# A change to a kernel

A Trainium2 kernel in raw Bass. Each change is traced through the code before it is run; then its result is given, and at the end why.

## The inputs

From the reference program:

~~~python
kernel_name = 'mk_adaln_attn_ffn_d1_seqx_r8_74b6df'
~~~

The reference program's inputs, by name, type and shape:

~~~text
x: float32 [8, 128, 512]
itok_B_14_62: int32 [8]
itok_B_3_7: int32 [8]
L0_cond_W: float32 [512, 512]
L0_cond_b: float32 [512]
L0_cond_lora_A: float32 [64, 512, 16]
L0_cond_lora_B: float32 [64, 512, 16]
L0_attn_Wq: float32 [512, 512]
L0_attn_Wkv: float32 [512, 256]
L0_attn_Wo: float32 [512, 512]
L0_attn_bo: float32 [512]
L0_cond2_A: float32 [8, 512, 16]
L0_cond2_B: float32 [8, 16, 512]
L0_ffn_A: float32 [64, 16, 512]
L0_ffn_B: float32 [64, 512, 16]
L0_ffn_Wr: float32 [64, 512]
~~~

## The kernel

This version passes the check below. Parts that the changes do not touch are left out, as marked.

~~~python
from contextlib import ExitStack
import concourse.bass as bass
from concourse import mybir
F32 = mybir.dt.float32
F32R = mybir.dt.float32r
BF16 = mybir.dt.bfloat16
I32 = mybir.dt.int32
ALU = mybir.AluOpType
ACT = mybir.ActivationFunctionType
AX_X = mybir.AxisListType.X
P = 128
def adaln_attn_ffn_kernel(nc, x, cond_ids, cond2_ids, W, b, lora_A, lora_B, Wq, Wkv, Wo, bo,
                          cond2_A, cond2_B, ffn_A, ffn_B, Wr, out):
    NBATCH, T, D = x.shape
    NPAIR = NBATCH // 2
    R = lora_A.shape[2]
    NLORA, NCOND2 = lora_A.shape[0], cond2_A.shape[0]
    KV = Wkv.shape[1]
    H, G, HD = 32, 8, 16
    REP = H // G
    C = D // P
    K, RF, _ = ffn_A.shape
    NI = K * RF // P
    NH = K * RF
    TOP8 = 2
    SCALE = float(HD) ** -0.5
    LORA_SCALE, FFN_SCALE = 2.0, 2.0
    FAR = -3.0e38
    assert T == P and NBATCH * R == P and G * HD == P and C == REP == 4 and 2 * K == P
    with ExitStack() as ctx:
        def sb(name, shape, dt=F32):
            return ctx.enter_context(nc.sbuf_tensor(name, shape, dt))
        def sem(name):
            return ctx.enter_context(nc.semaphore(name))
        def sems(name):
            return [sem(f"{name}{s}") for s in range(2)]
        ident = sb("ident", [P, P])
# ... lines 38 to 61 left out
        QKN = G // 2 * REP * P
        QX = [wf_flat[:, s * QKN:(s + 1) * QKN].rearrange("p (j n) -> p j n", j=G // 2) for s in range(2)]
        KX = [wf_flat[:, 2 * QKN + s * G * P:2 * QKN + (s + 1) * G * P].rearrange("p (j t) -> p j t", j=G)
# ... lines 65 to 73 left out
        w_sb = big[:, 0:C * D].rearrange("p (c n) -> p c n", c=C)
        wq_sb = big[:, C * D:2 * C * D].rearrange("p (c n) -> p c n", c=C)
        wkv_sb = big[:, 2 * C * D:2 * C * D + C * KV].rearrange("p (c n) -> p c n", c=C)
# ... lines 77 to 79 left out
        PT = [big[:, s * G * 4 * P:(s + 1) * G * 4 * P].rearrange("p (g n) -> p g n", g=G) for s in range(2)]
# ... lines 81 to 90 left out
        ids = sb("ids", [1, 2, NBATCH], I32)
        ca_sb = sb("ca_sb", [P, C, NBATCH * R])
        cb_sb = sb("cb_sb", [P, D])
# ... lines 94 to 97 left out
        cbT = sb("cbT", [P, C, P])
# ... lines 99 to 108 left out
        q_dram = nc.dram_tensor("q_dram", [2, NBATCH, P, REP * P], F32, kind="Internal").ap()
        k_dram = nc.dram_tensor("k_dram", [2, G, P, 2, P], F32, kind="Internal").ap()
# ... lines 111 to 116 left out
        X = [ctx.enter_context(nc.psum_tensor(f"X{s}", [P, 1024], F32)) for s in range(2)]
        CX = [ctx.enter_context(nc.psum_tensor(f"CX{s}", [P, 512], F32)) for s in range(2)]
        DN = [ctx.enter_context(nc.psum_tensor(f"DN{s}", [P, 512], F32)) for s in range(2)]
        bank = [X[0][:, 0:512], X[0][:, 512:1024], X[1][:, 0:512], X[1][:, 512:1024],
                CX[0][:, :], CX[1][:, :], DN[0][:, :], DN[1][:, :]]
        NB = len(bank)
        consts = sem("consts")
        pool_step = sem("pool_step")
# ... lines 125 to 127 left out
        ids_in = sem("ids_in")
        w_in = [sem(f"w_in{c}") for c in range(C)]
# ... lines 130 to 133 left out
        ca_in, cb_in = sem("ca_in"), sem("cb_in")
# ... lines 135 to 139 left out
        fb_ready = sem("fb_ready")
        pre_high = sem("pre_high")
        pre_ps = sem("pre_ps")
        pre_out = [sem("pre_dve"), sem("pre_act")]
# ... lines 144 to 148 left out
        kT_ps, khigh_ready, klow_ready, k_stored = sem("kT_ps"), sem("khigh_ready"), sem("klow_ready"), sem("k_stored")
        q_ps, qhigh_ready, qlow_ready, q_stored = sem("q_ps"), sem("qhigh_ready"), sem("qlow_ready"), sem("q_stored")
        qk_in, vpad_ready = sems("qk_in"), sems("vpad_ready")
# ... lines 152 to 160 left out
        o_ps, xb_ready, fin_ready, stored = sems("o_ps"), sems("xb_ready"), sems("fin_ready"), sems("stored")
        jobs = [("fold", n, part) for n in range(C + 1) for part in ("q", "kv")]
        jobs += [("bias_row", 0, "q"), ("bias_row", 0, "kv"), ("cbT", 0, ""), ("bias_col", 0, ""), ("bz", 0, "")]
        NFIRST = len(jobs)
        jobs += [("woT", r, "") for r in range(REP)] + [("faT", i, "") for i in range(NI)] + [("wrT", 0, "")]
        NLAST = len(jobs)
        jobs += [("wob", 0, "")] + [("mm", n, "") for n in range(3)]
        at = {job: j for j, job in enumerate(jobs)}
        SPLIT = ("fold", "cbT", "wob", "mm")
        by_act = [job[0] not in SPLIT and j % 2 == 1 for j, job in enumerate(jobs)]
        def finished(n):
            return n - sum(by_act[:n]), sum(by_act[:n])
        def wait_jobs(eng, n):
            eng.wait_ge(pre_out[0], finished(n)[0])
            if finished(n)[1]:
                eng.wait_ge(pre_out[1], finished(n)[1])
        def bank_number(j):
            if j < 2 * (C + 1):
                return j % NB
            if j < NFIRST:
                return (j + 2) % NB
            if j < NLAST:
                return (j - NFIRST + 2) % NB
            return 4 + (j - NLAST) % 2
        def job_bank(j):
            return bank[bank_number(j)]
        def jobs_before_bank(j):
            return max([k + 1 for k in range(j) if bank_number(k) == bank_number(j)] or [0])
        def job_io(job):
            kind, n, part = job
            o = job_bank(at[job])
            if kind == "fold" and part == "q":
                return (o.rearrange("p (g r d) -> p r g d", g=G, r=REP),
                        [wf[:, a, n, 0:D].rearrange("p (r g d) -> p r g d", r=REP, g=G) for a in range(2)])
            if kind == "fold":
                return (o[:, 0:KV].rearrange("p (g t d) -> p t g d", g=G, t=2),
                        [wf[:, a, n, D:D + KV].rearrange("p (t g d) -> p t g d", t=2, g=G) for a in range(2)])
            if kind == "bias_row" and part == "q":
                return (o.rearrange("p (g r d) -> p r g d", g=G, r=REP),
                        brow[:, 0:D].rearrange("p (r g d) -> p r g d", r=REP, g=G))
            if kind == "bias_row":
                return (o[:, 0:KV].rearrange("p (g t d) -> p t g d", g=G, t=2),
                        bkv_bc.rearrange("p (t g d) -> p t g d", t=2, g=G))
            if kind == "bias_col":
                return o[:, 0:REP], bq[:, :]
            if kind == "cbT":
                return o.rearrange("p (c n) -> p c n", c=C), [cbT_parts[:, a] for a in range(2)]
            if kind == "woT":
                return o.rearrange("p (c n) -> p c n", c=C), woT[:, :, n, :]
            if kind == "faT":
                return o.rearrange("p (c n) -> p c n", c=C), faT[:, :, n * P:(n + 1) * P]
            if kind == "wrT":
                return o[:, 0:C * K].rearrange("p (c n) -> p c n", c=C), faT[:, :, NH:NH + K]
            if kind == "wob":
                return o.rearrange("p (r n) -> p r n", r=REP), [wob_parts[:, a] for a in range(2)]
            if kind == "bz":
                return o[:, 0:1], bz[:, :]
            lo, hi = 512 * n, min(512 * n + 512, NH + K)
            return o[:, 0:hi - lo], [mm_parts[:, a, lo:hi] for a in range(2)]
        block = ctx.enter_context(nc.Block())
        @block.sync
        def _(sp):
            for c in range(C):
                sp.dma_start(w_sb[:, c, :], W.rearrange("(p c) n -> p c n", c=C)[:, c]).then_inc(w_in[c], 16)
                if c == 0:
                    sp.dma_start(ids[:, 0, :], cond_ids.rearrange("(a n) -> a n", a=1)).then_inc(ids_in, 16)
                    sp.dma_start(ids[:, 1, :], cond2_ids.rearrange("(a n) -> a n", a=1)).then_inc(ids_in, 16)
            sp.dma_start(b_sb[:, :], b.rearrange("(p c) -> p c", c=C)).then_inc(bias_in, 16)
            sp.dma_start(bo_sb[:, :], bo.rearrange("(p c) -> p c", c=C)).then_inc(bias_in, 16)
            for s in range(2):
                sp.dma_start(xs[s][:, :], x[s]).then_inc(x_in[s], 16)
            sp.wait_ge(ids_in, 32)
            with sp.Fori(0, NBATCH) as n:
                a = sp.value_load(ids[0:1, 0, bass.ds(n, 1)], min_val=0, max_val=NLORA - 1)
                sp.dma_start(la_sb[:, :, bass.ds(R * n, R)], lora_A[bass.ds(a, 1)].rearrange(
                    "a (p c) r -> p (a c) r", c=C)).then_inc(la_in, 16)
# ... lines 237 to 246 left out
            sp.dma_start(fb_raw[K:2 * K, 0:D * RF - 1], fbv[:, 1:D * RF]).then_inc(fb_in, 16)
            sp.wait_ge(pre_ps, at[("cbT", 0, "")] + 1)
            sp.dma_start(wr_sb, Wr).then_inc(wr_in, 16)
            sp.sem_inc(q_stored, 16)
            def store_q(i):
                sp.wait_ge(qlow_ready, i + 1)
                for a in range(2):
                    sp.dma_start(q_dram[a, bass.ds(2 * i, 2)].rearrange("n p f -> p n f"), q_parts[:, a, :, :].bitcast(F32))\
                      .then_inc(q_stored, 16)
            with sp.Fori(0, NPAIR - 1) as i:
                sp.wait_ge(xT_ps, 2 * i + 2)
                for s in range(2):
                    sp.dma_start(xs[s][:, :], x[bass.ds(2 * i + 2 + s, 1)].rearrange("a t n -> (a t) n"))\
                      .then_inc(x_in[s], 16)
                store_q(i)
            store_q(NPAIR - 1)
            sp.wait_ge(khigh_ready, 1)
            sp.dma_start(k_dram[0].rearrange("g p e t -> p g e t"), k_parts[0].bitcast(F32)).then_inc(k_stored, 16)
            sp.wait_ge(klow_ready, 1)
            sp.dma_start(k_dram[1].rearrange("g p e t -> p g e t"), k_parts[1].bitcast(F32)).then_inc(k_stored, 16)
            def load_qk(i, s):
                for a, (qa, ka) in enumerate(((0, 0), (0, 1), (1, 0))):
                    rows, n = slice(32 * a, 32 * a + 32), bass.ds(2 * i + s, 1)
                    sp.dma_start(QX[s][rows, :, :].bitcast(F32),
                                 q_dram[qa, n].rearrange("n (j x) f -> x (n j) f", x=32)).then_inc(qk_in[s], 16)
                    sp.dma_start(KX[s][rows, :, :].bitcast(F32).rearrange("x (j e) t -> x j (e t)", e=2),
                                 k_dram[ka, n].rearrange("n (j x) e t -> x (n j) (e t)", x=32)).then_inc(qk_in[s], 16)
            sp.wait_ge(q_stored, 32 * NPAIR + 16)
            sp.wait_ge(k_stored, 32)
            for s in range(2):
                load_qk(0, s)
            sp.wait_ge(kT_ps, 1)
            for s in range(2):
                sp.dma_start(xr[s], x[s]).then_inc(xr_in[s], 16)
            def store(i, s):
                sp.wait_ge(fin_ready[s], i + 1)
                sp.dma_start(out[bass.ds(2 * i + s, 1)].rearrange("a t n -> (a t) n"), fin[s][:, :])\
                  .then_inc(stored[s], 16)
            with sp.Fori(0, NPAIR - 1) as i:
                for s in range(2):
                    sp.wait_ge(st_ps[s], 4 * i + 4)
                    load_qk(i + 1, s)
                for s in range(2):
                    store(i, s)
                    sp.dma_start(xr[s], x[bass.ds(2 * i + 2 + s, 1)].rearrange("a t n -> (a t) n"))\
                      .then_inc(xr_in[s], 16)
            for s in range(2):
# ... lines 294 to 297 left out
        def _(pool):
            steps = [0]
            def then_wait(ins):
                steps[0] += 1
                ins.then_inc(pool_step, 1)
                pool.wait_ge(pool_step, steps[0])
            def band(t, low, high, pattern):
                then_wait(pool.memset(t, 1.0))
                then_wait(pool.affine_select(out=t, in_=t, compare_op=ALU.is_ge, fill=0.0, base=-low,
                                             pattern=[[-a, n] for a, n in pattern], channel_multiplier=1))
                then_wait(pool.affine_select(out=t, in_=t, compare_op=ALU.is_ge, fill=0.0, base=high,
                                             pattern=[[a, n] for a, n in pattern], channel_multiplier=-1))
            pool.wait_ge(ids_in, 32)
            with pool.Fori(0, NBATCH) as n:
                a = pool.value_load(ids[0:1, 0, bass.ds(n, 1)], min_val=0, max_val=NLORA - 1)
                pool.dma_start(lb_sb[:, :, bass.ds(R * n, R)], lora_B[bass.ds(a, 1)].rearrange(
                    "a (p c) r -> p (a c) r", c=C)).then_inc(lb_in, 16)
            band(ident[:, :], 0, 0, [(1, P)])
            then_wait(pool.tensor_copy(identb[:, :], ident[:, :]))
            band(own[:, :], 0, R - 1, [(R, NBATCH)])
            then_wait(pool.tensor_scalar(own2[:, :], own[:, :], LORA_SCALE, None, ALU.mult))
            then_wait(pool.memset(causal[:, :, :], 0.0))
            then_wait(pool.affine_select(out=causal[:, :, :], in_=causal[:, :, :], compare_op=ALU.is_ge,
# ... lines 321 to 327 left out
            pool.wait_ge(pool_step, steps[0] + 1)
            pool.memset(onespad[:, 0, 0:HD], 1.0)
            pool.memset(onespad[:, 1, HD:2 * HD], 1.0).then_inc(consts, 1)
            for n in range(NBATCH):
                a = pool.value_load(ids[0:1, 1, n:n + 1], min_val=0, max_val=NCOND2 - 1)
                pool.dma_start(cb_sb[R * n:R * (n + 1), :],
                               cond2_B[bass.ds(a, 1)].rearrange("a r n -> (a r) n")).then_inc(cb_in, 16)
            with pool.Fori(0, NBATCH) as n:
                a = pool.value_load(ids[0:1, 1, bass.ds(n, 1)], min_val=0, max_val=NCOND2 - 1)
                pool.dma_start(ca_sb[:, :, bass.ds(R * n, R)], cond2_A[bass.ds(a, 1)].rearrange(
                    "a (p c) r -> p (a c) r", c=C)).then_inc(ca_in, 16)
            pool.wait_ge(fb_in, 32)
# ... lines 340 to 343 left out
            for q in range(4):
                pool.wait_ge(fb_step, q + 1)
                last = pool.tensor_tensor(fb_low[:, 2 * q:2 * q + 2, :], fbv[:, 2 * q:2 * q + 2, :],
                                          fb_high[:, 2 * q:2 * q + 2, :].bitcast(F32), ALU.subtract)
            last.then_inc(fb_ready, 1)
            pool.wait_ge(wo_in, 16 * G)
            pool.tensor_copy(wo_high[:, :, :], wo_sb[:, :, :]).then_inc(fb_step, 1)
            pool.wait_ge(fb_step, 5)
            pool.tensor_tensor(wo_low, wo_sb[:, :, :], wo_high[:, :, :].bitcast(F32), ALU.subtract).then_inc(fb_ready, 1)
            def prepare(i):
                for s in range(2):
                    v = vn[:, bass.ds(2 * i + s, 1), :, :].rearrange("p n (l e) d -> p (n l) e d", e=2)
                    o = vpad[s][:, :, :].rearrange("p (l e) d -> p l e d", e=2)
                    pool.tensor_copy(o[:, :, 0, 0:HD], v[:, :, 0, :])
                    pool.tensor_copy(o[:, :, 1, HD:2 * HD], v[:, :, 1, :]).then_inc(vpad_ready[s], 1)
            def masks(i):
                for u in range(4):
                    for s in range(2):
                        pool.wait_ge(exp_ready[s], 4 * i + u + 1)
                        pool.sem_inc(pool_passed, 1)
                        pt = PT[s][:, 2 * u:2 * u + 2, :].rearrange("p g (r q) -> p (g r) q", q=P)
                        pool.affine_select(out=pt, in_=pt, compare_op=ALU.is_ge, fill=0.0, base=0,
                                           pattern=[[0, 2 * REP], [1, P]], channel_multiplier=-1)\
                            .then_inc(pm_ready[s], 1)
            def residual(i):
                for s in range(2):
                    pool.wait_ge(xr_in[s], 16 * i + 16)
                    pool.tensor_tensor(xr[s], xr[s], bo_bc, ALU.add).then_inc(xb_ready[s], 1)
            def context_low(i):
                pool.wait_ge(c_high[0], i + 1)
                pool.tensor_tensor(ctxT[:, 1, :, 0, :], c32[0].rearrange("p (r t) -> p r t", r=REP),
                                   ctxT[:, 0, :, 0, :].bitcast(F32), ALU.subtract).then_inc(ctx_ready[0], 1)
            pool.wait_ge(zeroed, 1)
            pool.wait_ge(bo_in, 16)
            pool.wait_ge(kT_ps, 1)
            pool.wait_ge(fb_ready, 2)
            for s in range(2):
                pool.tensor_copy(KX[s][96:96 + 2 * G], maxsel[96:96 + 2 * G, :].unsqueeze(2).broadcast_to([2 * G, G, P]))\
# ... lines 382 to 392 left out
            residual(NPAIR - 1)
        @block.scalar
        def _(act):
            for c in range(C):
                act.dma_start(wq_sb[:, c, :], Wq.rearrange("(p c) n -> p c n", c=C)[:, c]).then_inc(w_in[c], 16)
                act.dma_start(wkv_sb[:, c, :], Wkv.rearrange("(p c) n -> p c n", c=C)[:, c]).then_inc(w_in[c], 16)
            for c in range(C):
                act.wait_ge(w_in[c], 48)
                for parts, raw in ((w_parts, w_sb), (wq_parts, wq_sb), (wkv_parts, wkv_sb)):
                    last = act.activation(parts[:, 0, c], raw[:, c], ACT.Copy)
                last.then_inc(w_high, 1)
            act.wait_ge(bias_in, 32)
            act.activation(b_parts[:, 0], b_sb[:, :], ACT.Copy)
            act.wait_ge(lb_in, 16 * NBATCH)
            act.activation(lb_parts[:, 0], lb_sb, ACT.Copy).then_inc(ranks_high, 1)
            act.wait_ge(la_in, 16 * NBATCH)
            act.activation(la_parts[:, 0], la_sb, ACT.Copy).then_inc(ranks_high, 1)
            def act_jobs(first, end):
                for j in range(first, end):
                    src, dst = job_io(jobs[j])
                    if jobs[j][0] in SPLIT:
                        act.wait_ge(pre_ps, j + 1)
                        act.activation(dst[0], src, ACT.Copy).then_inc(pre_high, 1)
                    elif by_act[j]:
                        act.wait_ge(pre_ps, j + 1)
                        act.activation(dst, src, ACT.Copy).then_inc(pre_out[1], 1)
            act_jobs(0, NFIRST)
            wait_jobs(act, NFIRST)
            act.dma_start(bo_bc, bo.rearrange("(a n) -> a n", a=1).broadcast_to([P, D])).then_inc(bo_in, 16)
            def x_high(t, h):
                for s in range(2):
                    act.wait_ge(xT_ps, 2 * t + s + 1)
                    act.activation(xT[h][:, 0, :, s, :], X[1][:, s * 512:(s + 1) * 512].rearrange("p (c t) -> p c t", c=C),
                                   ACT.Copy).then_inc(xT_high, 1)
            def q_high(t):
                act.wait_ge(q_ps, t + 1)
                act.wait_ge(q_stored, 32 * t + 16)
                for r in range(REP):
                    act.activation(q_parts[:, 0, :, r * P:(r + 1) * P],
                                   X[0][:, 2 * r * P:2 * (r + 1) * P].rearrange("p (s t) -> p s t", s=2),
                                   ACT.Identity, bias=bq[:, r:r + 1]).then_inc(qhigh_ready, 1)
# ... lines 434 to 441 left out
            q_high(NPAIR - 1)
            act.wait_ge(kT_ps, 1)
            act.wait_ge(q_stored, 32 * NPAIR + 16)
            for e in range(2):
                last = act.activation(k_parts[0][:, :, e, :], X[0][:, :].rearrange("p (g t) -> p g t", g=G),
                                      ACT.Copy, scale=odd[:, e:e + 1])
            last.then_inc(khigh_ready, 1)
            act.wait_ge(fb_ready, 1)
            act_jobs(NFIRST, NLAST)
            act_jobs(NLAST, len(jobs))
            def maxima_turned(i):
                act.wait_ge(mT_ps[1], i + 1)
                for j in range(G // 2):
                    act.activation(QX[1][96:96 + 2 * G, j, :], DN[1][96:96 + 2 * G, :], ACT.Copy).then_inc(mT_ready[1], 1)
            def numerators(i):
                for u in range(4):
                    for s in range(2):
                        act.wait_ge(st_ps[s], 4 * i + u + 1)
                        act.activation(PT[s][:, 2 * u:2 * u + 2, :], X[s][:, :].rearrange(
                            "p (g n) -> p g n", g=2), ACT.Exp, scale=SCALE).then_inc(exp_ready[s], 1)
            def context_high(i):
                for s in range(2):
                    act.wait_ge(c_ready[s], i + 1)
                    act.activation(ctxT[:, 0, :, s, :], c32[s].rearrange("p (r t) -> p r t", r=REP), ACT.Copy)\
                       .then_inc(c_high[s], 1)
            def experts(i):
                for s in range(2):
                    act.wait_ge(topk[s], i + 1)
                    act.activation(ex[s], rs[s], ACT.Exp, bias=nmax[s][:, :]).then_inc(gexp[s], 1)
                for s in range(2):
                    act.wait_ge(hGT_ps[s], i + 1)
                    act.activation(hGT[s][:, 0], X[s][:, :].rearrange("p (i t) -> p i t", i=NI), ACT.Copy)\
                       .then_inc(hGT_high[s], 1)
# ... lines 475 to 484 left out
        def _(dve):
# ... lines 486 to 498 left out
            dve.tensor_tensor(la_parts[:, 1], la_sb, la_parts[:, 0].bitcast(F32), ALU.subtract).then_inc(ranks_low, 1)
            def dve_jobs(first, end):
                for j in range(first, end):
                    src, dst = job_io(jobs[j])
                    if jobs[j][0] in SPLIT:
                        dve.wait_ge(pre_high, sum(job[0] in SPLIT for job in jobs[:j + 1]))
                        if jobs[j][0] == "cbT":
                            dve.tensor_copy(cbT[:, :, :], src)
                        dve.tensor_tensor(dst[1], src, dst[0].bitcast(F32), ALU.subtract).then_inc(pre_out[0], 1)
                    elif not by_act[j]:
                        dve.wait_ge(pre_ps, j + 1)
                        dve.tensor_copy(dst, src).then_inc(pre_out[0], 1)
            dve_jobs(0, NFIRST)
            wait_jobs(dve, NFIRST)
            dve.wait_ge(consts, 1)
            dstep = sems("dstep")
            CHAIN = 9
            def x_low(t, h):
                for s in range(2):
                    dve.wait_ge(xT_high, 2 * t + s + 1)
                    dve.tensor_tensor(xT[h][:, 1, :, s, :], X[1][:, s * 512:(s + 1) * 512].rearrange("p (c t) -> p c t", c=C),
                                      xT[h][:, 0, :, s, :].bitcast(F32), ALU.subtract).then_inc(xT_ready, 1)
            def over_x(t, h, more=True):
                dve.wait_ge(u_ps, t + 1)
                for s in range(2):
                    last = dve.tensor_scalar(uT[:, 0, s, :], DN[0][:, s * P:(s + 1) * P],
                                             own2[:, bass.ds(2 * t + s, 1)], None, ALU.mult)
                last.then_inc(u_high, 1)
                dve.wait_ge(u_high, t + 1)
                for s in range(2):
                    last = dve.scalar_tensor_tensor(out=uT[:, 1, s, :], in0=DN[0][:, s * P:(s + 1) * P],
                                                    scalar=own2[:, bass.ds(2 * t + s, 1)],
                                                    in1=uT[:, 0, s, :].bitcast(F32), op0=ALU.mult, op1=ALU.subtract)
                last.then_inc(u_ready, 1)
                for r in range(REP):
                    dve.wait_ge(qhigh_ready, 4 * t + r - r % 2 + 2)
                    last = dve.scalar_tensor_tensor(
                        out=q_parts[:, 1, :, r * P:(r + 1) * P],
                        in0=X[0][:, 2 * r * P:2 * (r + 1) * P].rearrange("p (s t) -> p s t", s=2),
                        scalar=bq[:, r:r + 1], in1=q_parts[:, 0, :, r * P:(r + 1) * P].bitcast(F32),
                        op0=ALU.add, op1=ALU.subtract)
                last.then_inc(qlow_ready, 1)
                if more:
                    x_low(t + 1, 1 - h)
                dve.wait_ge(kv_ps, t + 1)
                for s in range(2):
                    for n, o in enumerate((kn, vn)):
                        last = dve.tensor_tensor(
                            o[:, :, bass.ds(2 * t + s, 1), :].rearrange("p g j d -> p g (j d)"),
                            CX[s][:, n * P:(n + 1) * P].rearrange("p (g d) -> p g d", g=G),
                            bkv_bc[:, n * P:(n + 1) * P].rearrange("p (g d) -> p g d", g=G), ALU.add)
                last.then_inc(kv_ready, 1)
                dve.wait_ge(zx_ps, t + 1)
                for s in range(2):
                    last = dve.tensor_scalar(zx[:, bass.ds(2 * t + s, 1), :].rearrange("p n t -> p (n t)"),
                                             DN[1][:, s * P:(s + 1) * P], bz[:, 0:1],
                                             own[:, bass.ds(2 * t + s, 1)], ALU.add, ALU.mult)
                last.then_inc(zx_ready, 1)
# ... lines 557 to 560 left out
            for h in range(2):
                over_x(NPAIR - 2 + h, h, more=(h == 0))
            dve.wait_ge(zx_ready, NPAIR)
            dve.wait_ge(khigh_ready, 1)
            for e in range(2):
                last = dve.scalar_tensor_tensor(
                    out=k_parts[1][:, :, e, :], in0=X[0][:, :].rearrange("p (g t) -> p g t", g=G),
                    scalar=odd[:, e:e + 1], in1=k_parts[0][:, :, e, :].bitcast(F32), op0=ALU.mult, op1=ALU.subtract)
            last.then_inc(klow_ready, 1)
            dve.wait_ge(fb_ready, 1)
            dve_jobs(NFIRST, NLAST)
            wait_jobs(dve, NLAST)
            def maxima(i, with_jobs=False):
                for u in range(REP):
                    for s in range(2):
                        dve.wait_ge(s_ps[s], 4 * i + u + 1)
                        dve.reduce_max(mx[s][:, u, :], X[s][:, :].rearrange("p (g k) -> p g k", g=G), AX_X)\
                           .then_inc(max_ready[s], 1)
                    if with_jobs and u:
                        dve_jobs(NLAST + u - 1, NLAST + u)
                for s in range(2):
                    dve.wait_ge(max_ready[s], 4 * i + 4)
                    dve.tensor_scalar(mhl[s][:, :, :, 0], mx[s][:, :, :], -1.0, None, ALU.mult)\
                       .then_inc(mhi_ready[s], 1)
                for s in range(2):
                    dve.wait_ge(mhi_ready[s], i + 1)
                    dve.scalar_tensor_tensor(out=mhl[s][:, :, :, 1], in0=mx[s][:, :, :], scalar=-1.0,
                                             in1=mhl[s][:, :, :, 0], op0=ALU.mult, op1=ALU.subtract)\
                       .then_inc(m_ready[s], 1)
                dve.wait_ge(mT_ps[0], i + 1)
                for j in range(G // 2):
                    dve.tensor_copy(QX[0][96:96 + 2 * G, j, :], DN[0][96:96 + 2 * G, :]).then_inc(mT_ready[0], 1)
                if with_jobs:
                    dve_jobs(len(jobs) - 1, len(jobs))
            def context_and_gates(i):
                for s in range(2):
                    dve.wait_ge(den_ps[s], i + 1)
# ... lines 598 to 602 left out
                def z_sums(s):
                    dve.wait_ge(z_ps[s], i + 1)
                    dve.scalar_tensor_tensor(out=z32[s], in0=DN[s][:, 0:P],
                                             scalar=own[:, bass.ds(2 * i + s, 1)],
                                             in1=zx[:, bass.ds(2 * i + s, 1), :].rearrange("p n t -> p (n t)"),
                                             op0=ALU.mult, op1=ALU.add).then_inc(z_sum[s], 1)
                def z_highs(s):
                    dve.wait_ge(z_sum[s], i + 1)
                    dve.tensor_copy(zT[:, 0, s, :], z32[s]).then_inc(z_high[s], 1)
                def z_lows(s):
                    dve.wait_ge(z_high[s], i + 1)
                    dve.tensor_tensor(zT[:, 1, s, :], z32[s], zT[:, 0, s, :].bitcast(F32), ALU.subtract)\
                       .then_inc(z_ready[s], 1)
# ... lines 616 to 624 left out
                def step(n, run):
                    for s in range(2):
                        if n > 1:
                            dve.wait_ge(dstep[s], CHAIN * i + n - 1)
                            dve.sem_inc(dve_passed, 1)
                        run(s).then_inc(dstep[s], 1)
# ... lines 631 to 634 left out
                for s in range(2):
                    dve.wait_ge(dstep[s], CHAIN * i + 2)
                    dve.tensor_scalar(nmax[s][:, :], top[s][:, 0:1], -1.0, None, ALU.mult).then_inc(topk[s], 1)
                step(3, lambda s: dve.match_replace(rest[s], top[s][:, 0:8], rs[s], FAR))
                step(4, lambda s: dve.max(top[s][:, 8:16], rest[s]))
# ... lines 640 to 658 left out
            def finish(i):
                for s in range(2):
                    dve.wait_ge(o_ps[s], i + 1)
                    dve.wait_ge(xb_ready[s], i + 1)
                    dve.tensor_tensor(fin[s][:, :], CX[s][:, :], xr[s], ALU.add).then_inc(fin_ready[s], 1)
# ... lines 664 to 671 left out
        def _(pe):
            def three(o, stationary, moving, start, stop):
                pe.matmul(o, stationary[0], moving[0], start=start, stop=False)
                pe.matmul(o, stationary[0], moving[1], start=False, stop=False)
                return pe.matmul(o, stationary[1], moving[0], start=False, stop=stop)
            def both(view):
                return [view(0), view(1)]
            def turn_x(t):
                for s in range(2):
                    pe.wait_ge(x_in[s], 16 * t + 16)
                    for c in range(C):
                        last = pe.transpose(X[1][:, (s * C + c) * P:(s * C + c + 1) * P], xs[s][:, c::C], ident[:, :])
                    last.then_inc(xT_ps, 1)
            def over_pair(t, h, more=True):
                pe.wait_ge(xT_ready, 2 * t + 2)
                for c in range(C):
                    last = three(DN[0][:, 0:2 * P], both(lambda a: la_parts[:, a, c]), both(lambda a: xT[h][:, a, c]),
                                 start=(c == 0), stop=(c == C - 1))
                last.then_inc(u_ps, 1)
                for r in range(REP):
                    o = X[0][:, 2 * r * P:(2 * r + 2) * P]
                    for c in range(C):
                        three(o, both(lambda a: wf[:, a, c, r * P:(r + 1) * P]), both(lambda a: xT[h][:, a, c]),
                              start=(c == 0), stop=False)
                    if r == 0:
                        pe.wait_ge(u_ready, t + 1)
                    last = three(o, both(lambda a: wf[:, a, C, r * P:(r + 1) * P]), both(lambda a: uT[:, a]),
                                 start=False, stop=True)
                last.then_inc(q_ps, 1)
                if more:
                    turn_x(t + 1)
                for s in range(2):
                    for c in range(C):
                        three(CX[s][:, 0:KV], both(lambda a: xT[h][:, a, c, s, :]), both(lambda a: wf[:, a, c, D:D + KV]),
                              start=(c == 0), stop=False)
                    last = three(CX[s][:, 0:KV], both(lambda a: uT[:, a, s, :]), both(lambda a: wf[:, a, C, D:D + KV]),
                                 start=False, stop=True)
                last.then_inc(kv_ps, 1)
                for c in range(C):
                    last = three(DN[1][:, 0:2 * P], both(lambda a: cbT_parts[:, a, c]), both(lambda a: xT[h][:, a, c]),
                                 start=(c == 0), stop=(c == C - 1))
                last.then_inc(zx_ps, 1)
            def over_x():
                pe.wait_ge(ranks_low, 2)
                wait_jobs(pe, NFIRST)
                with pe.Fori(0, NPAIR // 2 - 1) as i:
                    for h in range(2):
                        over_pair(2 * i + h, h)
                for h in range(2):
                    over_pair(NPAIR - 2 + h, h, more=(h == 0))
                pe.wait_ge(kv_ready, NPAIR)
                for g in range(G):
                    last = pe.transpose(X[0][:, g * P:(g + 1) * P], kn[:, g, :, :].rearrange("p j d -> p (j d)"), ident[:, :])
                last.then_inc(kT_ps, 1)
                pe.wait_ge(zx_ready, NPAIR)
            def run_job(j):
                kind, n, part = jobs[j]
                o = job_bank(j)
                if NFIRST <= j < NFIRST + NB:
                    if bank_number(j) == 0:
                        pe.wait_ge(klow_ready, 1)
                else:
                    wait_jobs(pe, jobs_before_bank(j))
                if kind in ("fold", "bias_row"):
                    pe.wait_ge(ranks_low, 1)
                    rhs = wq_parts if part == "q" else wkv_parts
                    for c in range(C):
                        lhsT = both(lambda a: lb_parts[:, a, c] if kind == "fold"
                                    else b_parts[:, a, c:c + 1].broadcast_to([P, P]))
                        last = three(o[:, 0:rhs.shape[3]], lhsT, both(lambda a: rhs[:, a, c]),
                                     start=(c == 0), stop=(c == C - 1))
                elif kind == "bias_col":
                    wait_jobs(pe, at[("bias_row", 0, "q")] + 1)
                    for r in range(REP):
                        last = pe.matmul(o[:, r:r + 1], brow[0:1, r * P:(r + 1) * P], ident[0:1, 0:1],
                                         start=True, stop=True)
                elif kind in ("cbT", "woT", "faT", "wrT"):
                    if kind == "cbT":
                        pe.wait_ge(cb_in, 16 * NBATCH)
                    if kind == "woT" and n == 0:
                        pe.wait_ge(wo_in, 16 * G)
                    if kind == "faT" and n == 0:
                        pe.wait_ge(fa_in, 32)
                    if kind == "wrT":
                        pe.wait_ge(wr_in, 16)
                    rows = {"cbT": cb_sb[:, :], "woT": wo_sb[:, n % REP, :], "faT": fa_sb[:, n, :], "wrT": wr_sb}[kind]
                    m = rows.shape[0]
                    for c in range(C):
                        last = pe.transpose(o[:, c * m:(c + 1) * m], rows[:, c::C], ident[0:m, 0:m])
                elif kind == "wob":
                    wait_jobs(pe, at[("woT", REP - 1, "")] + 1)
                    for r in range(REP):
                        for c in range(C):
                            last = pe.matmul(o[:, r * P:(r + 1) * P], woT[:, c, r, :], cbT[:, c, :],
                                             start=(c == 0), stop=(c == C - 1))
                elif kind == "bz":
                    wait_jobs(pe, at[("cbT", 0, "")] + 1)
                    for c in range(C):
                        last = pe.matmul(o[:, 0:1], cbT[:, c, :], bo_sb[:, c:c + 1], start=(c == 0), stop=(c == C - 1))
                else:
                    wait_jobs(pe, at[("wrT", 0, "")] + 1)
                    pe.wait_ge(ca_in, 16 * NBATCH)
                    lo, hi = 512 * n, min(512 * n + 512, NH + K)
                    for c in range(C):
                        last = pe.matmul(o[:, 0:hi - lo], ca_sb[:, c, :], faT[:, c, lo:hi],
                                         start=(c == 0), stop=(c == C - 1))
                last.then_inc(pre_ps, 1)
            for c in range(C):
                pe.wait_ge(w_low, c + 1)
                for j in range(2 * C):
                    _, n, part = jobs[j]
                    rhs = wq_parts if part == "q" else wkv_parts
                    last = three(job_bank(j)[:, 0:rhs.shape[3]], both(lambda a: w_parts[:, a, c, n::C]),
                                 both(lambda a: rhs[:, a, c]), start=(c == 0), stop=(c == C - 1))
                    if c == C - 1:
                        last.then_inc(pre_ps, 1)
            for j in range(2 * C, NFIRST):
                if j == NFIRST - 2:
                    pe.wait_ge(consts, 1)
                    wait_jobs(pe, 4)
                    turn_x(0)
                run_job(j)
            over_x()
            for j in range(NFIRST, NLAST):
                run_job(j)
            wait_jobs(pe, NLAST)
            pe.wait_ge(maxsel_ready, 2)
            def experts_out(i, s, n):
                if n == 0:
                    pe.wait_ge(hGT_ready[s], i + 1)
                last = three(CX[s][:, :], both(lambda a: hGT[s][:, a, n, :]), both(lambda a: fb_parts[a][:, n, :]),
                             start=False, stop=(n == NI - 1))
                if n == NI - 1:
                    last.then_inc(o_ps[s], 1)
            def scores(i, before=None):
                for u in range(REP):
                    for s in range(2):
                        if u == 0:
                            pe.wait_ge(qk_in[s], 6 * 16 * (i + 1))
                            if before is not None:
                                pe.wait_ge(hGT_ready[s], before + 1)
                        else:
                            pe.wait_ge(max_ready[s], 4 * i + u)
                        for half in range(2):
                            pe.matmul(X[s][:, half * 512:(half + 1) * 512], identb[:, :], causal[:, :, :],
                                      start=True, stop=False)
                            for j in (2 * half, 2 * half + 1):
                                last = pe.matmul(X[s][:, j * 2 * P:(j + 1) * 2 * P], QX[s][0:96, j, u * P:(u + 1) * P],
                                                 KX[s][0:96, 2 * j:2 * j + 2, :], start=False, stop=(j % 2 == 1))
                        last.then_inc(s_ps[s], 1)
                        if before is not None:
                            experts_out(before, 0, 2 * u + s)
                    if before is None:
                        run_job(NLAST + u)
                for s in range(2):
                    pe.wait_ge(m_ready[s], i + 1)
                    for r in range(REP):
                        last = pe.matmul(DN[s][96:96 + 2 * G, r * P:(r + 1) * P], mhl[s][:, r, :, :], identb[:, :],
                                         start=True, stop=True)
                    last.then_inc(mT_ps[s], 1)
                    if before is not None:
                        experts_out(before, 1, s)
                for u in range(4):
# ... lines 835 to 857 left out
                def z_from_context(s):
                    pe.wait_ge(ctx_ready[s], i + 1)
                    for r in range(REP):
                        last = three(DN[s][:, 0:P], both(lambda a: wob_parts[:, a, r]), both(lambda a: ctxT[:, a, r, s, :]),
                                     start=(r == 0), stop=(r == REP - 1))
                    last.then_inc(z_ps[s], 1)
                def attention_out(s):
                    for r in range(REP):
                        three(CX[s][:, :], both(lambda a: ctxT[:, a, r, s, :]), both(lambda a: wo_parts[a][:, r, :]),
                              start=(r == 0), stop=False)
# ... lines 868 to 885 left out
            scores(0)
            wait_jobs(pe, len(jobs))
            pe.wait_ge(fb_ready, 2)
            with pe.Fori(0, NPAIR - 1) as i:
                attention_and_hidden(i)
# ... lines 891 to 897 left out
_INS = ['x', 'itok_B_14_62', 'itok_B_3_7', 'L0_cond_W', 'L0_cond_b', 'L0_cond_lora_A', 'L0_cond_lora_B',
        'L0_attn_Wq', 'L0_attn_Wkv', 'L0_attn_Wo', 'L0_attn_bo', 'L0_cond2_A', 'L0_cond2_B',
        'L0_ffn_A', 'L0_ffn_B', 'L0_ffn_Wr']
_OUTS = [((8, 128, 512), 'float32')]
def kernel(**inputs):
# ... lines 903 to 908 left out
    for name in _INS:
        a = _np.ascontiguousarray(inputs[name])
        arrays[f"in_{name}_dram"] = a
        args.append(nc.dram_tensor(f"in_{name}_dram", a.shape, _mybir.dt.from_np(a.dtype), kind="ExternalInput").ap())
    for i, (shape, dtype) in enumerate(_OUTS):
        dt = _mybir.dt.from_np(_np.dtype(dtype))
        args.append(nc.dram_tensor(f"out_{i}_dram", shape, dt, kind="ExternalOutput").ap())
# ... lines 916 to 919 left out
~~~

## The check

Each version is built for the chip and then run in the instruction-level simulator with its race detector on. The run must end, and the outputs must be finite and agree with the reference within bounds. A version can fail by a data race, a semaphore race, a deadlock, NaN or inf, wrong values, a read of memory that it has not written, or a refusal by the build. The simulator fills memory that was never written with NaN and refuses most reads of bytes that still belong to an earlier tile. The race detector takes semaphore waits and drains, with what follows from them, as order. Queue order serves between TensorE's matmuls and transposes, except in the row-tile case below; on another engine it does not order a compute instruction's write after an earlier compute instruction's read, whatever the distance. It also counts as data races, when nothing orders them, two engines on one PSUM bank and 32-partition quadrant, reads included; two matmuls from different row tiles of one tiling mode into one bank and quadrant; and two Pool instructions in which different Q7 cores both read or both write the same 16 partitions, the cores being counted from each operand's start partition. A wait on an engine's compute instruction covers its earlier compute instructions. Most reads of SBUF or PSUM bytes last written under another tensor's name are refused, padding included.

## Change 1, to the kernel above

~~~diff
--- before.py
+++ after.py
@@ -165,6 +165,7 @@
         jobs += [("woT", r, "") for r in range(REP)] + [("faT", i, "") for i in range(NI)] + [("wrT", 0, "")]
         NLAST = len(jobs)
         jobs += [("wob", 0, "")] + [("mm", n, "") for n in range(3)]
+        NSCORES = len(jobs) - 2
         at = {job: j for j, job in enumerate(jobs)}
         SPLIT = ("fold", "cbT", "wob", "mm")
         by_act = [job[0] not in SPLIT and j % 2 == 1 for j, job in enumerate(jobs)]
@@ -180,12 +181,13 @@
             if j < NFIRST:
                 return (j + 2) % NB
             if j < NLAST:
-                return (j - NFIRST + 2) % NB
+                return (2, 3, 4, 5, 6, 7, 3, 5, 7, 2, 4, 0, 1)[j - NFIRST]
             return 4 + (j - NLAST) % 2
         def job_bank(j):
             return bank[bank_number(j)]
-        def jobs_before_bank(j):
-            return max([k + 1 for k in range(j) if bank_number(k) == bank_number(j)] or [0])
+        def wait_bank(eng, j):
+            k = max(k for k in range(j) if bank_number(k) == bank_number(j))
+            eng.wait_ge(pre_out[by_act[k]], finished(k + 1)[by_act[k]])
         def job_io(job):
             kind, n, part = job
             o = job_bank(at[job])
@@ -217,14 +219,19 @@
                 return o[:, 0:1], bz[:, :]
             lo, hi = 512 * n, min(512 * n + 512, NH + K)
             return o[:, 0:hi - lo], [mm_parts[:, a, lo:hi] for a in range(2)]
+        def load_wqkv(eng, c):
+            eng.dma_start(wq_sb[:, c, :], Wq.rearrange("(p c) n -> p c n", c=C)[:, c]).then_inc(w_in[c], 16)
+            eng.dma_start(wkv_sb[:, c, :], Wkv.rearrange("(p c) n -> p c n", c=C)[:, c]).then_inc(w_in[c], 16)
         block = ctx.enter_context(nc.Block())
         @block.sync
         def _(sp):
-            for c in range(C):
+            for c in range(2):
                 sp.dma_start(w_sb[:, c, :], W.rearrange("(p c) n -> p c n", c=C)[:, c]).then_inc(w_in[c], 16)
-                if c == 0:
-                    sp.dma_start(ids[:, 0, :], cond_ids.rearrange("(a n) -> a n", a=1)).then_inc(ids_in, 16)
-                    sp.dma_start(ids[:, 1, :], cond2_ids.rearrange("(a n) -> a n", a=1)).then_inc(ids_in, 16)
+            sp.dma_start(ids[:, 0, :], cond_ids.rearrange("(a n) -> a n", a=1)).then_inc(ids_in, 16)
+            sp.dma_start(ids[:, 1, :], cond2_ids.rearrange("(a n) -> a n", a=1)).then_inc(ids_in, 16)
+            for c in range(2, C):
+                sp.dma_start(w_sb[:, c, :], W.rearrange("(p c) n -> p c n", c=C)[:, c]).then_inc(w_in[c], 16)
+                load_wqkv(sp, c)
             sp.dma_start(b_sb[:, :], b.rearrange("(p c) -> p c", c=C)).then_inc(bias_in, 16)
             sp.dma_start(bo_sb[:, :], bo.rearrange("(p c) -> p c", c=C)).then_inc(bias_in, 16)
             for s in range(2):
@@ -248,6 +255,16 @@
             sp.wait_ge(pre_ps, at[("cbT", 0, "")] + 1)
             sp.dma_start(wr_sb, Wr).then_inc(wr_in, 16)
             sp.sem_inc(q_stored, 16)
+            def load_q(i, s):
+                for a, part in enumerate((0, 0, 1)):
+                    sp.dma_start(QX[s][32 * a:32 * a + 32, :, :].bitcast(F32),
+                                 q_dram[part, bass.ds(2 * i + s, 1)].rearrange("n (j x) f -> x (n j) f", x=32))\
+                      .then_inc(qk_in[s], 16)
+            def load_k(i, s):
+                for a, part in enumerate((0, 1, 0)):
+                    sp.dma_start(KX[s][32 * a:32 * a + 32, :, :].bitcast(F32).rearrange("x (j e) t -> x j (e t)", e=2),
+                                 k_dram[part, bass.ds(2 * i + s, 1)].rearrange("n (j x) e t -> x (n j) (e t)", x=32))\
+                      .then_inc(qk_in[s], 16)
             def store_q(i):
                 sp.wait_ge(qlow_ready, i + 1)
                 for a in range(2):
@@ -260,22 +277,17 @@
                       .then_inc(x_in[s], 16)
                 store_q(i)
             store_q(NPAIR - 1)
+            sp.wait_ge(kT_ps, 1)
+            sp.wait_ge(q_stored, 32 * NPAIR + 16)
+            for s in range(2):
+                load_q(0, s)
             sp.wait_ge(khigh_ready, 1)
             sp.dma_start(k_dram[0].rearrange("g p e t -> p g e t"), k_parts[0].bitcast(F32)).then_inc(k_stored, 16)
             sp.wait_ge(klow_ready, 1)
             sp.dma_start(k_dram[1].rearrange("g p e t -> p g e t"), k_parts[1].bitcast(F32)).then_inc(k_stored, 16)
-            def load_qk(i, s):
-                for a, (qa, ka) in enumerate(((0, 0), (0, 1), (1, 0))):
-                    rows, n = slice(32 * a, 32 * a + 32), bass.ds(2 * i + s, 1)
-                    sp.dma_start(QX[s][rows, :, :].bitcast(F32),
-                                 q_dram[qa, n].rearrange("n (j x) f -> x (n j) f", x=32)).then_inc(qk_in[s], 16)
-                    sp.dma_start(KX[s][rows, :, :].bitcast(F32).rearrange("x (j e) t -> x j (e t)", e=2),
-                                 k_dram[ka, n].rearrange("n (j x) e t -> x (n j) (e t)", x=32)).then_inc(qk_in[s], 16)
-            sp.wait_ge(q_stored, 32 * NPAIR + 16)
             sp.wait_ge(k_stored, 32)
             for s in range(2):
-                load_qk(0, s)
-            sp.wait_ge(kT_ps, 1)
+                load_k(0, s)
             for s in range(2):
                 sp.dma_start(xr[s], x[s]).then_inc(xr_in[s], 16)
             def store(i, s):
@@ -285,7 +297,8 @@
             with sp.Fori(0, NPAIR - 1) as i:
                 for s in range(2):
                     sp.wait_ge(st_ps[s], 4 * i + 4)
-                    load_qk(i + 1, s)
+                    load_q(i + 1, s)
+                    load_k(i + 1, s)
                 for s in range(2):
                     store(i, s)
                     sp.dma_start(xr[s], x[bass.ds(2 * i + 2 + s, 1)].rearrange("a t n -> (a t) n"))\
@@ -312,6 +325,10 @@
                 a = pool.value_load(ids[0:1, 0, bass.ds(n, 1)], min_val=0, max_val=NLORA - 1)
                 pool.dma_start(lb_sb[:, :, bass.ds(R * n, R)], lora_B[bass.ds(a, 1)].rearrange(
                     "a (p c) r -> p (a c) r", c=C)).then_inc(lb_in, 16)
+            for n in range(NBATCH):
+                a = pool.value_load(ids[0:1, 1, n:n + 1], min_val=0, max_val=NCOND2 - 1)
+                pool.dma_start(cb_sb[R * n:R * (n + 1), :],
+                               cond2_B[bass.ds(a, 1)].rearrange("a r n -> (a r) n")).then_inc(cb_in, 16)
             band(ident[:, :], 0, 0, [(1, P)])
             then_wait(pool.tensor_copy(identb[:, :], ident[:, :]))
             band(own[:, :], 0, R - 1, [(R, NBATCH)])
@@ -328,10 +345,6 @@
             pool.wait_ge(pool_step, steps[0] + 1)
             pool.memset(onespad[:, 0, 0:HD], 1.0)
             pool.memset(onespad[:, 1, HD:2 * HD], 1.0).then_inc(consts, 1)
-            for n in range(NBATCH):
-                a = pool.value_load(ids[0:1, 1, n:n + 1], min_val=0, max_val=NCOND2 - 1)
-                pool.dma_start(cb_sb[R * n:R * (n + 1), :],
-                               cond2_B[bass.ds(a, 1)].rearrange("a r n -> (a r) n")).then_inc(cb_in, 16)
             with pool.Fori(0, NBATCH) as n:
                 a = pool.value_load(ids[0:1, 1, bass.ds(n, 1)], min_val=0, max_val=NCOND2 - 1)
                 pool.dma_start(ca_sb[:, :, bass.ds(R * n, R)], cond2_A[bass.ds(a, 1)].rearrange(
@@ -393,9 +406,8 @@
             residual(NPAIR - 1)
         @block.scalar
         def _(act):
-            for c in range(C):
-                act.dma_start(wq_sb[:, c, :], Wq.rearrange("(p c) n -> p c n", c=C)[:, c]).then_inc(w_in[c], 16)
-                act.dma_start(wkv_sb[:, c, :], Wkv.rearrange("(p c) n -> p c n", c=C)[:, c]).then_inc(w_in[c], 16)
+            for c in range(2):
+                load_wqkv(act, c)
             for c in range(C):
                 act.wait_ge(w_in[c], 48)
                 for parts, raw in ((w_parts, w_sb), (wq_parts, wq_sb), (wkv_parts, wkv_sb)):
@@ -447,8 +459,7 @@
                                       ACT.Copy, scale=odd[:, e:e + 1])
             last.then_inc(khigh_ready, 1)
             act.wait_ge(fb_ready, 1)
-            act_jobs(NFIRST, NLAST)
-            act_jobs(NLAST, len(jobs))
+            act_jobs(NFIRST, len(jobs))
             def maxima_turned(i):
                 act.wait_ge(mT_ps[1], i + 1)
                 for j in range(G // 2):
@@ -561,23 +572,24 @@
             for h in range(2):
                 over_x(NPAIR - 2 + h, h, more=(h == 0))
             dve.wait_ge(zx_ready, NPAIR)
+            dve.wait_ge(fb_ready, 1)
+            dve_jobs(NFIRST, NFIRST + 6)
             dve.wait_ge(khigh_ready, 1)
             for e in range(2):
                 last = dve.scalar_tensor_tensor(
                     out=k_parts[1][:, :, e, :], in0=X[0][:, :].rearrange("p (g t) -> p g t", g=G),
                     scalar=odd[:, e:e + 1], in1=k_parts[0][:, :, e, :].bitcast(F32), op0=ALU.mult, op1=ALU.subtract)
             last.then_inc(klow_ready, 1)
-            dve.wait_ge(fb_ready, 1)
-            dve_jobs(NFIRST, NLAST)
-            wait_jobs(dve, NLAST)
+            dve_jobs(NFIRST + 6, NSCORES)
+            wait_jobs(dve, NSCORES)
             def maxima(i, with_jobs=False):
                 for u in range(REP):
                     for s in range(2):
                         dve.wait_ge(s_ps[s], 4 * i + u + 1)
                         dve.reduce_max(mx[s][:, u, :], X[s][:, :].rearrange("p (g k) -> p g k", g=G), AX_X)\
                            .then_inc(max_ready[s], 1)
-                    if with_jobs and u:
-                        dve_jobs(NLAST + u - 1, NLAST + u)
+                    if with_jobs and u >= 2:
+                        dve_jobs(NSCORES + u - 2, NSCORES + u - 1)
                 for s in range(2):
                     dve.wait_ge(max_ready[s], 4 * i + 4)
                     dve.tensor_scalar(mhl[s][:, :, :, 0], mx[s][:, :, :], -1.0, None, ALU.mult)\
@@ -590,8 +602,6 @@
                 dve.wait_ge(mT_ps[0], i + 1)
                 for j in range(G // 2):
                     dve.tensor_copy(QX[0][96:96 + 2 * G, j, :], DN[0][96:96 + 2 * G, :]).then_inc(mT_ready[0], 1)
-                if with_jobs:
-                    dve_jobs(len(jobs) - 1, len(jobs))
             def context_and_gates(i):
                 for s in range(2):
                     dve.wait_ge(den_ps[s], i + 1)
@@ -688,6 +698,7 @@
                     last = three(DN[0][:, 0:2 * P], both(lambda a: la_parts[:, a, c]), both(lambda a: xT[h][:, a, c]),
                                  start=(c == 0), stop=(c == C - 1))
                 last.then_inc(u_ps, 1)
+                wait_jobs(pe, NFIRST)
                 for r in range(REP):
                     o = X[0][:, 2 * r * P:(2 * r + 2) * P]
                     for c in range(C):
@@ -713,7 +724,7 @@
                 last.then_inc(zx_ps, 1)
             def over_x():
                 pe.wait_ge(ranks_low, 2)
-                wait_jobs(pe, NFIRST)
+                wait_jobs(pe, NFIRST - 1)
                 with pe.Fori(0, NPAIR // 2 - 1) as i:
                     for h in range(2):
                         over_pair(2 * i + h, h)
@@ -727,11 +738,10 @@
             def run_job(j):
                 kind, n, part = jobs[j]
                 o = job_bank(j)
-                if NFIRST <= j < NFIRST + NB:
-                    if bank_number(j) == 0:
-                        pe.wait_ge(klow_ready, 1)
+                if NFIRST <= j < NLAST and bank_number(j) < 2:
+                    pe.wait_ge(klow_ready, 1)
                 else:
-                    wait_jobs(pe, jobs_before_bank(j))
+                    wait_bank(pe, j)
                 if kind in ("fold", "bias_row"):
                     pe.wait_ge(ranks_low, 1)
                     rhs = wq_parts if part == "q" else wkv_parts
@@ -792,7 +802,7 @@
                     turn_x(0)
                 run_job(j)
             over_x()
-            for j in range(NFIRST, NLAST):
+            for j in range(NFIRST, NSCORES):
                 run_job(j)
             wait_jobs(pe, NLAST)
             pe.wait_ge(maxsel_ready, 2)
@@ -821,8 +831,8 @@
                         last.then_inc(s_ps[s], 1)
                         if before is not None:
                             experts_out(before, 0, 2 * u + s)
-                    if before is None:
-                        run_job(NLAST + u)
+                    if before is None and 1 <= u <= 2:
+                        run_job(NSCORES + u - 1)
                 for s in range(2):
                     pe.wait_ge(m_ready[s], i + 1)
                     for r in range(REP):
~~~

### Trace

1. The hunks, in order.
- `NSCORES = len(jobs) - 2` is added.
- `bank_number` gets a 13-entry tuple for jobs NFIRST to NLAST-1.
- `jobs_before_bank` becomes `wait_bank`, which waits on one `pre_out` semaphore.
- `load_wqkv` is added. SP takes Wq/Wkv for c=2,3 and ACT keeps c=0,1. The ids loads follow W c=1.
- `load_qk` splits into `load_q` and `load_k`. The first `load_q` precedes the k stores.
- The Pool `cb_sb` loads move before `band`.
- ACT's two `act_jobs` calls merge.
- DVE runs jobs NFIRST to NFIRST+5 before `khigh_ready`, and the rest up to NSCORES before `maxima`.
- `maxima` and `scores` take the last two jobs at other points.
- PE `over_x` waits for NFIRST-1 jobs. `over_pair` waits for NFIRST after u.
- `run_job` takes new bank waits.

2. Job numbers. Folds are 0-9, `bias_row` 10 and 11, `cbT` 12, `bias_col` 13, `bz` 14, so NFIRST=15. `X[s]` with 1024 columns viewed as `(i t)` gives NI=8. Then woT is 15-18, faT 19-26, wrT 27, NLAST=28, wob 28, mm 29-31, the length is 32 and NSCORES=30. The tuple needs 28-15=13 entries and has 13. ACT owns 11, 13, 15, 17, 19, 21, 23, 25, 27. DVE owns 10, 14 and the even ones 16-26. Split jobs end on DVE.

3. Does every bank reuse wait for the right reader? The first-phase banks are unchanged: 8→0, 9→1, 10→4, 11→5, 12→6, 13→7, 14→0. `wait_bank` gives k=0, 1, 4, 5, 6, 7, 8, all folds. Their DVE subtract follows `pre_high`, so the ACT read is covered. The second phase, with k:
- 15→bank 2 (k=2), 16→3 (3), 17→4 (10), 18→5 (11), 19→6 (12), 20→7 (13).
- 21→3 (k=16, DVE), 22→5 (18, DVE), 23→7 (20, DVE), 24→2 (15, ACT), 25→4 (17, ACT).
- 26→0 and 27→1 wait on `klow_ready`.
- 28→4 (25, ACT), 29→5 (22, DVE), 30→4 (28), 31→5 (29).

Each `finished(k + 1)` component counts jobs that one engine retires in order, and a bool index is legal on list and tuple. Semaphore values for k=16: 17 jobs less {11,13,15} gives `pre_out[0] >= 14`. Only the DVE increments it.

4. Are the over_x tenants of those banks gone before jobs 15-20? Banks 2 and 3 held xT, whose last readers precede `xT_ready`. Bank 6 (u) is closed by `u_ready`, banks 4 and 5 by `kv_ready`, and bank 7 by `pe.wait_ge(zx_ready, NPAIR)` at the end of `over_x`. Banks 0 and 1 hold kT. Both ACT and DVE read it, and `klow_ready` follows `khigh_ready`. Closed.

5. The weaker wait in `over_x`. `wait_jobs(pe, 14)` is `pre_out[0] >= 12` and `pre_out[1] >= 2`. It covers job 12 in bank 6, which u overwrites, and all folds in `wf`. Job 14 read bank 0. The new `wait_jobs(pe, NFIRST)`, 13 and 2, stands before the first q matmul into `X[0]`. In the loop the constant threshold stays met.

6. Weight loads. `w_in[c]` gets one increment of 16 for W and two from `load_wqkv`, total 48 for each c, matching `act.wait_ge(w_in[c], 48)`. The ids still give 32. The cb loads follow `pool.wait_ge(ids_in, 32)`. They write `cb_sb`, an own tensor, and count 128 in `cb_in`, which PE awaits before `cbT`. `pool_step` is untouched.

7. Can the reordered DVE and ACT jobs deadlock? DVE needs `fb_ready >= 1`, then jobs 16, 18, 20 with `pre_ps` 17, 19, 21. PE issues 15-20 on waits already met plus `wo_in` and `fa_in`. Job 21 needs DVE 16. Job 24 needs ACT 15, and ACT reaches it after `kT_ps` and `q_stored`. DVE then takes `khigh_ready`, which ACT raised without needing DVE's jobs 16, 18, 20, and raises `klow_ready`, so 26 and 27 go on. Pool's first `fb_ready` increment is printed after `fb_in` and `fb_step`; a part before it, lines 340 to 343, is left out. No printed wait closes a cycle.

8. Jobs 28-31. wob waits for 19 jobs and mm for 28, so woT, faT and cbT are written. PE runs 28 and 29 before `scores(0)`. `wait_jobs(pe, NLAST)` then frees `X[0]` and `X[1]`, while 28 and 29 sit in CX, which the scores do not touch. After u=1 PE runs 30, after u=2 it runs 31. DVE finished 28 and 29 before `maxima`, then takes 30 after its u=2 maxima and 31 after u=3. PE's u=3 needs `max_ready >= 3`, issued before DVE's job 30. ACT serves `pre_high` for all four ahead of `maxima_turned`. The `pre_high` count for job j counts SPLIT jobs up to j, unchanged. No cycle. The later `wait_jobs(pe, len(jobs))` still precedes CX reuse.

9. Is `load_q` safe so early? `QX` lies in `wf_flat` columns 0 to 4095, formerly fold weights read by PE. `sp.wait_ge(kT_ps, 1)` follows all those matmuls in PE's order. The q data in DRAM is complete at `q_stored >= 144`; the Trainium skill's DMA page says the full count means the data has landed. That is 128 of stores plus 16 of the initial `sem_inc`, and every term is needed. `load_k` follows `k_stored >= 32`. Per side 3+3 loads give 96, as `6 * 16 * (i + 1)` wants, and a new pair starts only after `st_ps[s] >= 4i+4`, past the PE wait.

10. Does an alias break under the new order? ACT waits for `q_stored` before writing `k_parts`, so `k_parts[0]` may share bytes with `q_parts`. Three orders are lost: the k store before `load_q` writes QX; the final q store before DVE writes woT and faT; and the k store before wob and mm0 are written, formerly held by `qk_in` ahead of job 28. The allocation of `k_parts`, `q_parts`, `woT`, `faT`, `wob_parts` and `mm_parts` is left out (lines 38 to 108). What prints: woT and faT writes already ran beside the k stores before the change, so they do not share with `k_parts`. Pool writes `KX` rows 96 and up after `kT_ps` with no wait for the k stores, which keeps `k_parts` off the KX columns. `fb_ready`, the wait that guards the woT/faT destinations, moved ahead of the DVE jobs with them. No printed line shows an overlap; this remains the open risk.

11. Same-engine order on DVE. Jobs 16, 18, 20 follow `dve.wait_ge(zx_ready, NPAIR)`, which covers every earlier DVE read. `wait_jobs(dve, NSCORES)` covers the jobs before `maxima`. The `kT` transposes' reads of `kn` precede `pre_ps` 17 in PE order.

12. Weighing. Bank, count and progress checks all close. The riskiest new access is `load_q(0, s)` into `QX` before the k stores, closed against PE by `sp.wait_ge(kT_ps, 1)`. Only an unprinted alias could turn it, or the early job writes, into a data race. The forecast is a pass.

Verdict before the run: it passes the check (chance of passing: 77 in 100).

### Result

The version failed with a data race.

~~~text
RaceCondition: Single-core race (core 0)
READ(ident) without proper synchronization with prior op WRITE(ident) which is Pool instruction #24, but this READ is only synchronized with Pool instructions through #4.
Prior Instruction I-427 :  PL TensorScalarAffineSelect wait:S[pool_step]>=2 out=[dt.float32@ident_set:[[128, 128], [1, 128]]] in=[R[Pool_zero], dt.float32@ident_set:[[128, 128], [1, 128]]] base=0 pattern=[[1, 128]] channel_multiplier=-1 compare_op=AluOpType.is_ge fill_value=nan  update:S[pool_step]++1
Current Instruction I-1536 :  PE Matmult wait:S[cb_in]>=128 out=[dt.float32@DN0_set:[[512, 128], [1, 128]]] in=[dt.float32@ident_set:[[128, 128], [1, 128]], dt.float32@cb_sb_set:[[512, 128], [4, 128]]] start_tensor_calc=True stop_tensor_calc=True is_transpose=True tile_size=(128, 128) tile_position=(0, 0) 
~~~

## Trying a fix

PE I-1536 reads `ident` in a transpose of `cb_sb`, job 12 (`cbT`), after only `cb_in>=128`. The unfinished writer is Pool I-427, instruction #24, the second `affine_select` of `band(ident...)`; PE is ordered only through Pool #4. Before the change, Pool issued the `cb_sb` loads after that band, its `pool_step` waits and the `consts` increment, so a full `cb_in` also proved `ident` complete. Moving those loads ahead of `band` removed that order. PE's own `wait_ge(consts, 1)` comes at j == NFIRST - 2 = 13, one job late. The repair must order `ident` before job 12. Waiting beside `cb_in` does so and keeps the early loads. The other printed PE readers of `ident`, `turn_x`, `bias_col` and the later transposes, already follow a `consts` wait.

~~~diff
--- before.py
+++ after.py
@@ -758,4 +758,5 @@
                 elif kind in ("cbT", "woT", "faT", "wrT"):
                     if kind == "cbT":
+                        pe.wait_ge(consts, 1)
                         pe.wait_ge(cb_in, 16 * NBATCH)
                     if kind == "woT" and n == 0:
~~~

`consts` is raised after every `pool_step` wait of the `ident` band, so the transposes of job 12 read a finished identity. No count changes, and the later wait for the same value is already met. The old `cb_in` wait implied the same Pool progress, so no new cycle is expected. A fault hidden so far could still come from an alias behind left-out allocations, chiefly the early `load_q` or the early `woT` and `faT` writes; a pass is more likely. Chance of passing: 80 in 100.

The patched version passed the check.

The passing run confirms that ordering `ident` before job 12 was what the check lacked; the patched version was not run on a chip. The patch cures the fault and keeps the early loads, but `cbT` cannot overlap the rest of Pool's constants. "The old `cb_in` wait implied the same Pool progress" is slightly too strong: it proved the `pool_step` waits passed, not that the last `onespad` memset had completed.

## Why change 1 failed

The deciding rule is in the check: only semaphore waits and drains, with what follows from them, order engines. The Trainium skill's architecture page agrees that engines are independent unless a semaphore stands between them.

A chip has the same gap: nothing holds PE back if Pool is late with `ident`, and `cbT` could be built from an unfinished identity. How often timing would expose it was not measured.

The trace in hindsight. Step 6 missed the fault by what it left out. It said "The cb loads follow `pool.wait_ge(ids_in, 32)`" and "`pool_step` is untouched", checking the target buffer and the count of 128. It never asked what else `cb_in` had guaranteed from its old place. Listing the operands of the `cbT` transpose shows `ident`. Step 8 counted that `cbT` is written by then, but did not ask whether the `ident` used to build it was finished.

Step 10 put the risk in an unprinted alias, and step 12 ranked `load_q(0, s)` as riskiest. The forecast of a pass in step 12 was false: the race was on `ident`. The patched version keeps that early load and the early jobs, and passed, so no such alias fault shows in the simulator. The banks and thresholds of steps 3 and 5 hold.

To carry over. When a DMA or another instruction that raises a semaphore is moved earlier on its issuing engine, list every operand of the instructions that stand behind a wait on that semaphore, and check which of them were ordered only because the moved instruction came after other accesses of that engine.
